# A change to a kernel

A Trainium2 kernel in raw Bass. Each change is traced through the code before it is run; then its result is given, and at the end why.

## The inputs

The reference program's inputs, by name, type and shape:

~~~text
x: float32 [1, 256, 256]
ctx_1024: float32 [1, 4096, 256]
fside_Bx16xSxS2_0: float32 [1, 16, 256, 4096]
mask_Bx16xSxS2_bk1: bool [1, 16, 256, 4096]
mask_Bx1x1xS2_ff0: float32 [1, 1, 1, 4096]
L0_xattn_Wq: float32 [1024, 256]
L0_xattn_bq: float32 [1024]
L0_xattn_Wk: float32 [1024, 256]
L0_xattn_bk: float32 [1024]
L0_xattn_Wv: float32 [1024, 256]
L0_xattn_bv: float32 [1024]
L0_xattn_Wo: float32 [256, 1024]
L0_xattn_bo: float32 [256]
L0_attn_w_kv_down: float32 [256, 128]
L0_attn_w_kv_up: float32 [128, 2048]
L0_attn_w_q: float32 [256, 1024]
L0_attn_w_out: float32 [1024, 256]
L0_ffn_U1: float32 [256, 64]
L0_ffn_V1: float32 [64, 1024]
L0_ffn_b1: float32 [1024]
L0_ffn_U2: float32 [1024, 64]
L0_ffn_V2: float32 [64, 256]
L0_ffn_b2: float32 [256]
L1_xattn_cq_w: float32 [256, 256]
L1_xattn_cq_b: float32 [256]
L1_xattn_ck_w: float32 [256, 256]
L1_xattn_ck_b: float32 [256]
L1_xattn_cv_w: float32 [256, 256]
L1_xattn_cv_b: float32 [256]
L1_xattn_co_w: float32 [256, 256]
L1_xattn_co_b: float32 [256]
L1_xattn_co_g: float32 [256]
L1_xattn_co_be: float32 [256]
L1_xattn_sq_w: float32 [256, 256]
L1_xattn_sq_b: float32 [256]
L1_xattn_sk_w: float32 [256, 256]
L1_xattn_sk_b: float32 [256]
L1_xattn_sv_w: float32 [256, 256]
L1_xattn_sv_b: float32 [256]
L1_xattn_so_w: float32 [256, 256]
L1_xattn_so_b: float32 [256]
L1_xattn_so_g: float32 [256]
L1_xattn_so_be: float32 [256]
L1_xattn_fi_w: float32 [256, 1024]
L1_xattn_fi_b: float32 [1024]
L1_xattn_fo_w: float32 [1024, 256]
L1_xattn_fo_b: float32 [256]
L1_xattn_fo_g: float32 [256]
L1_xattn_fo_be: float32 [256]
L1_attn_Wq: float32 [128, 128]
L1_attn_Wk: float32 [128, 128]
L1_attn_Wv: float32 [128, 128]
L1_attn_Wo: float32 [256, 128]
L1_attn_bo: float32 [256]
L1_ffn_switch_w: float32 [256, 8]
L1_ffn_switch_b: float32 [8]
L1_ffn_w1: float32 [8, 256, 1024]
L1_ffn_b1: float32 [8, 1024]
L1_ffn_w2: float32 [8, 1024, 256]
L1_ffn_b2: float32 [8, 256]
~~~

## The kernel

This version passes the check below. Parts that the changes do not touch are left out, as marked.

~~~python
from contextlib import ExitStack
import numpy as np
import concourse.bass as bass
from concourse import mybir
F32 = mybir.dt.float32
F32R = mybir.dt.float32r
U8 = mybir.dt.uint8
ALU = mybir.AluOpType
ACT = mybir.ActivationFunctionType
AX = mybir.AxisListType
P = 128
TOK = 256
QT = TOK // P
CH = 256
# ... lines 15 to 18 left out
FT = FF // P
EXPERTS = 8
BANK = 512
CHUNKS = KEYS // BANK
KT = KEYS // P
PIECES = 4
PIECE = KEYS // PIECES
EPS = 1e-5
TINY = 2.0**-60
D0, D1, DL = 64, 16, 8
COLS, NCOLS = {}, 0
# ... lines 30 to 33 left out
ROWS, LATE = {}, {}
for _rows, _names in ((ROWS, (("xv", 1024), ("xo", CH), ("f2", CH), ("cv", CH))),
                      (LATE, (("co_b", CH), ("co_g", CH), ("co_be", CH), ("so_b", CH), ("so_g", CH),
                              ("so_be", CH), ("fo_b", CH), ("fo_g", CH), ("fo_be", CH), ("lo", CH),
                              ("switch", EXPERTS), ("rank", EXPERTS)))):
    _at = 0
    for _name, _n in _names:
        _rows[_name] = _at, _n
        _at += _n
NROWS, NLATE = (sum(n for _, n in r.values()) for r in (ROWS, LATE))
# ... lines 44 to 49 stand in the diff
    TURNS = 4
    QK = 2 + CHUNKS
    def __init__(self, first_fill):
        self.first_fill = first_fill
        self.f0 = first_fill + self.QK
        v, t = KT // 2, 2 * CHUNKS
        self.at = {"v": 0, "t0": v, "qk": v + t}
        self.at["t1"] = self.at["qk"] + self.QK
        self.at["t2"] = self.at["t1"] + t
        self.at["next"] = self.at["t3_last"] = self.at["t2"] + t
        self.at["t3"] = self.at["next"] + self.QK
        self.per_turn = self.at["t3"] + t
        self.end_fill = self.f0 + (self.TURNS - 1) * self.per_turn + self.at["t3_last"] + t
    def fill(self, g, what, k=0):
        return g * self.per_turn + (self.f0 + self.at[what] + k)
# ... lines 65 to 78 left out
def program(nc, a):
    ctx = ExitStack()
    with ctx:
        starts = {}
        def sbuf(name, shape):
            tensor = ctx.enter_context(nc.sbuf_tensor(name + "_sb", shape, F32))
            starts[name] = nc.sbuf_base - 4 * int(np.prod(shape[1:]))
            return tensor
        def rounded(name, arena, at, shape):
            return nc.alloc_sbuf_tensor_at(name + "_sb", [P, *shape], F32R, offset=starts[arena] + 4 * at)
# ... lines 89 to 92 left out
        f_oT0 = X0.end_fill
        f_hT1 = f_oT0 + 8
# ... lines 95 to 103 left out
        f_oT1 = f_v1 + KT // 2
        f_xT4 = f_oT1 + 1
# ... lines 106 to 112 left out
        w_arena = sbuf("w_arena", [P, 4 * KEYS])
        c_arena = sbuf("c_arena", [P, 2 * KEYS])
        k_arena = sbuf("k_arena", [P, 2 * KEYS])
        v_arena = sbuf("v_arena", [P, KT * 256])
        m_arena = sbuf("m_arena", [P, 2 * KEYS // 4])
        o_arena = sbuf("o_arena", [P, 2048])
        p_arena = sbuf("p_arena", [P, 2048])
        rows = sbuf("rows", [P, NROWS])
        cols = sbuf("cols", [P, NCOLS])
        ident = sbuf("ident", [P, P])
        fold = sbuf("fold", [P, 64])
        x = sbuf("x", [P, QT, CH])
        hT = sbuf("hT", [P, CT, TOK])
        q_arena = sbuf("q_arena", [P, 4 * TOK])
        q_whole0 = sbuf("q_whole0", [P, TOK])
        wq_stage = sbuf("wq_stage", [P, CT, P])
        wk_stage = sbuf("wk_stage", [P, CT, P])
        wv_stage = sbuf("wv_stage", [P, CT, 256])
        acc_sb = sbuf("acc_sb", [P, P])
        row_max = sbuf("row_max", [P, 2])
        no_key = sbuf("no_key", [P, 3, 2])
        exp_bias = sbuf("exp_bias", [P, QT, 2])
        piece_sum = sbuf("piece_sum", [P, 4, 2, PIECES])
        row_sum = sbuf("row_sum", [P, 4, 2])
        row_inv = sbuf("row_inv", [P, 4, 2])
        stats = sbuf("stats", [P, QT, 6])
        mean_var = sbuf("mean_var", [P, QT, 2])
        deviation = sbuf("deviation", [P, QT])
        q_bias = sbuf("q_bias", [P, 28])
        s_max = sbuf("s_max", [P, 4, QT])
        s_sum = sbuf("s_sum", [P, 4, QT])
# ... lines 144 to 149 stand in the diff
            if len(shape) == 1:
                return ap
            names = "abcd"[:len(shape)]
            return ap.rearrange(f"p ({' '.join(names)}) -> p {' '.join(names)}",
                                **{k: v for k, v in zip(names[1:], shape[1:])})
        side = view(w_arena, 0, QT, 2, KEYS)
        ctxT = view(c_arena, 0, CT, KEYS)
        keys_split = rounded("keys_split", "k_arena", 0, (2, KEYS))
        q_split = rounded("q_split", "q_arena", 0, (2, 2, TOK))
        values = view(v_arena, 0, KT, 256)
# ... lines 160 to 162 left out
        o_cross1, h = view(o_arena, 1024, QT, CH), view(o_arena, 1536, QT, CH)
# ... lines 164 to 198 left out
        def small_views(arena, at, s):
            v = {}
            for name, shape in (("qz", (HEADS, TOK)), ("kT", (s.groups, TOK)), ("v", (QT, s.width)),
                                ("p", (4, QT, TOK)), ("oT", (s.groups, TOK)), ("pT", (2, QT, TOK)),
                                ("masked", (2, QT, TOK) if s.causal else (1, 1))):
                if at + int(np.prod(shape)) > arena.shape[1]:
                    arena, at = k_arena, 0
                v[name] = view(arena, at, *shape)
                at += int(np.prod(shape))
# ... lines 208 to 213 left out
        def row(name):
            at, n = (ROWS if name in ROWS else LATE)[name]
            return (rows if name in ROWS else late)[:, at:at + n]
        def col(name, i=0):
            return cols[:, bass.ds(COLS[name][0] + i, 1)]
# ... lines 219 to 223 left out
        x_loaded, cols_loaded, ident_loaded, rows_loaded = map(sem, ("x_loaded", "cols_loaded", "ident_loaded", "rows_loaded"))
# ... lines 225 to 244 left out
        filled, drained = sem("filled"), sem("drained")
        scores_ready, scores_used = sem("scores_ready"), sem("scores_used")
        masked, bias_ready, exp_done = sem("masked"), sem("bias_ready"), sem("exp_done")
# ... lines 248 to 253 left out
        proj_done, x_updated = sem("proj_done"), sem("x_updated")
# ... lines 255 to 258 left out
        sp_passed, act_passed, dve_passed = sem("sp_passed"), sem("act_passed"), sem("dve_passed")
        (PROJ_X0, PROJ_A0, PROJ_F0, PROJ_C, PROJ_A1, PROJ_FI, PROJ_A2, PROJ_ROUTE) = range(8)
        PROJ_BANK = [ACC, BACK, BACK, ACC, BACK, ACC, BACK, ACC]
        LN_X0, LN_A0, LN_F0, LN_X1, LN_CO, LN_SO, LN_FO, LN_A2, LN_MOE = range(9)
        UP_X0, UP_A0, UP_F0, UP_CO, UP_SO, UP_FO, UP_A2 = range(7)
        block = ctx.enter_context(nc.Block())
        @block.sync
        def _(sp):
            def wait_then(sem_, value):
                sp.wait_ge(sem_, value)
                sp.sem_inc(sp_passed)
# ... lines 270 to 283 left out
            def load(dst, src, done):
                sp.dma_start(dst, src).then_inc(done, 16)
# ... lines 286 to 288 left out
            load(ident[:, :], a["ident"], ident_loaded)
            load(fold[:, :], a["fold"], ident_loaded)
            load(cols[:, :], a["cols"], cols_loaded)
# ... lines 292 to 300 left out
            def next_unit(g, u, last):
# ... lines 302 to 306 left out
                for i in range(PIECES):
                    wait_then(filled, X0.probs_fill(g, u, last, 2 * i + 1, 1) + 1)
                    load_side(u % 2, i, g * 2 + (u + 2) // 2)
            def turn(g, last):
                if not last:
                    wait_then(filled, X0.fill(g, "t0"))
                    load_wv(g + 1)
                next_unit(g, 0, last)
                if not last:
                    wait_then(filled, X0.fill(g, "qk", 2 + CHUNKS))
# ... lines 317 to 319 left out
                if not last:
                    wait_then(filled, X0.fill(g, "next", 2 + CHUNKS))
                    load_qk(a["x_wq"], a["x_wk"], g * 2 + 3)
                    next_unit(g, 3, last)
            wait_then(filled, X0.f0)
# ... lines 325 to 333 left out
            for dst, name in ((a0_down, "a_down"), (a0_q, "a_q"), (a0_k, "a_kup"), (a0_v, "a_vup"),
                              (a0_o, "a_out"), (f_U1, "f_U1"), (f_U2, "f_U2")):
                load(dst, tiled(name), w_block0)
# ... lines 337 to 340 left out
            wait_then(proj_done, PROJ_X0 + 1)
            load(mask_raw, a["key_mask"], key_mask_loaded)
            def load_q(n):
                at = n % PAIRS * P
                load((wk_stage, wq_stage)[n % 2][:, :, :], tiled("c_wq")[:, :, at:at + P], q_loaded[n % 2])
            wait_then(filled, f_k1 + CHUNKS)
            load_q(0)
            wait_then(filled, f_k1 + 2 * CHUNKS)
            load_q(1)
            wait_then(filled, f_v1 + KT // 2)
# ... lines 351 to 358 left out
            for dst, name in ((a2_q, "l_wq"), (a2_k, "l_wk"), (a2_v, "l_wv"), (a2_o, "l_wo"),
                              (switch_w, "switch_w")):
                load(dst, tiled(name), w_attn2)
            wait_then(values_copied, PAIRS + 1)
            for dst, name in ((a1_q, "s_wq"), (a1_k, "s_wk"), (a1_v, "s_wv"), (a1_o, "s_wo"),
                              (fi_w, "fi_w"), (fo_w, "fo_w")):
                load(dst, tiled(name), w_block1)
# ... lines 366 to 376 left out
            with sp.Fori(0, EXPERTS // 2 - 1) as i:
                for k in range(2):
                    wait_then(filled, i * (2 * FT) + (f_moe + (k + 1) * FT))
# ... lines 380 to 386 left out
        def _(pool):
            pool.wait_ge(proj_done, PROJ_X0 + 1)
            nc.gpsimd.memset(B0["qz"], 0.0).then_inc(q_zeroed, 1)
            def load_stack(n, i):
                at = slice(32 * (n % 4), 32 * (n % 4 + 1))
                keys = slice(i * PIECE, (i + 1) * PIECE)
                for b, part in enumerate((0, 1, 0)):
                    pool.dma_start(stack[n % 2][32 * b:32 * (b + 1), keys], key_parts[at, n // 4, part, keys]
# ... lines 395 to 405 left out
            pool.wait_ge(filled, f_v1 + KT // 2)
# ... lines 407 to 419 left out
                nc.gpsimd.tensor_copy(pair_values[:, n % 2, :, :, 0:D1],
                                      values[:, :, n * 2 * D1:(n + 1) * 2 * D1].rearrange("p k (j d) -> p k j d", j=2)
                                      ).then_inc(values_copied, 1)
            pool.wait_ge(normed1, PAIRS)
            nc.gpsimd.memset(B1["qz"], 0.0).then_inc(q_zeroed, 1)
        @block.scalar
        def _(act):
            def drain(f, dst, src=None, func=ACT.Copy, **kw):
                act.wait_ge(filled, f + 1)
# ... lines 429 to 435 stand in the diff
                for q in range(QT):
                    act.wait_ge(filled, f + q + 1)
                    act.sem_inc(act_passed)
                    nc.scalar.activation(q_whole0[:, q * P:(q + 1) * P], psum[:, 4 + q % 2, 0:P], ACT.Identity,
                                         bias=q_bias[:, bass.ds(m, 1)], scale=TINY * D0**-0.5).then_inc(drained, 1)
                act.wait_ge(drained, f + 2)
                for j in range(2):
                    own = slice(64 * j, 64 * (j + 1))
                    for part in range(2):
# ... lines 445 to 453 stand in the diff
                        for j in range(2):
                            own = slice(64 * j, 64 * (j + 1))
# ... lines 456 to 463 stand in the diff
                nc.scalar.activation(side[:, u % 2, j, keys], side[:, u % 2, j, keys], ACT.Exp,
                                     bias=exp_bias[:, u % 2, j:j + 1], scale=1.0 / TINY,
                                     accum_out=piece_sum[:, u, j, i:i + 1]).then_inc(exp_done, 1)
            def exps(g, u, ks=range(2 * PIECES)):
                for k in ks:
# ... lines 469 to 476 stand in the diff
                        nc.scalar.activation(probsT[:, t % 2, j, :, :],
                                             psum[:, 4 + j, :].rearrange("p (i q) -> p i q", i=4),
                                             ACT.Copy).then_inc(drained, 1)
                    if beside is not None and t >= CHUNKS // 2:
                        exps(g, beside, (t - CHUNKS // 2,))
                act.wait_ge(pv_done, g * 4 + (u + 1))
                nc.scalar.activation(acc_sb[:, :], psum[:, ACC, 0:P], ACT.Copy).then_inc(acc_copied, 1)
            def cross(X, n0):
                def turn(g, last):
                    for k in range(KT // 2):
                        act.wait_ge(filled, X.fill(g, "v", k) + 1)
                        nc.scalar.activation(values[:, 2 * k:2 * k + 2, :], psum[:, 4 + k % 2, :]
                                             .rearrange("p (k n) -> p k n", k=2), ACT.Copy).then_inc(drained, 1)
                        if k >= KT // 4:
                            exps(g, 0, (k - KT // 4,))
                    probs(g, 0, last)
                    q_k(X.fill(g, "qk"), g * 2 + 1, (g, 1))
# ... lines 494 to 510 stand in the diff
                    act.wait_ge(filled, f + 1)
                    for j in range(s.per):
                        sl = slice(j * s.slot, (j + 1) * s.slot)
                        bias = dict(bias=q_bias[sl, 24 + g:25 + g]) if s.index == 1 else {}
                        last = nc.scalar.activation(B["qz"][sl, g * s.per + j, :], ring(f)[sl, 0:TOK],
                                                    ACT.Identity if bias else ACT.Copy, scale=s.q_scale, **bias)
                    last.then_inc(drained, 1)
                for g in range(s.groups):
                    f = s.f_k + g
                    if s.index == 1:
                        drain(f, B["kT"][:, g, :], ring(f)[:, 0:TOK], ACT.Identity, bias=col("sk", g))
# ... lines 522 to 526 left out
                for i in range(HEADS + 3):
                    if i < HEADS:
                        act.wait_ge(sm_max, HEADS * s.index + i + 1)
                        for q in range(QT):
                            src = B["masked"][:, i % 2, q, :] if s.causal else psum[:, i % 4, q * TOK:(q + 1) * TOK]
                            nc.scalar.activation(B["p"][:, i % 4, q, :], src, ACT.Exp,
                                                 bias=s_max[:, i % 4, q:q + 1],
                                                 accum_out=s_sum[:, i % 4, q:q + 1]).then_inc(sm_exp, 1)
                    if i >= 3:
                        hd = i - 3
                        drain(s.f_t + hd, B["pT"][:, hd % 2, :, :],
                              ring(s.f_t + hd).rearrange("p (k q) -> p k q", k=QT))
            deviations(LN_X0)
            drain_hT(f_hT0)
            act.wait_ge(filled, 2)
            nc.scalar.activation(deviation[:, :], deviation[:, :], ACT.Copy).then_inc(drained, 1)
            act.wait_ge(q_bias_ready, 1)
            act.wait_ge(cols_loaded, 16)
            cross(X0, 0)
            for k in range(8):
                drain(f_oT0 + k, oT0[:, k, :], ring(f_oT0 + k)[:, 0:TOK])
            deviations(LN_A0)
            drain_hT(f_hT1)
            drain(f_lat, latT[:, 0, :], ring(f_lat)[:, 0:TOK])
            small(A0)
# ... lines 552 to 557 stand in the diff
            deviations(LN_X1)
            drain_hT(f_hT3)
            for m in range(2):
                for c in range(CHUNKS):
                    act.wait_ge(filled, f_k1 + m * CHUNKS + c + 1)
                    nc.scalar.activation(key_parts[:, m, 0, c * BANK:(c + 1) * BANK], ring(f_k1 + m * CHUNKS + c),
                                         ACT.Identity, bias=col("ck", m)).then_inc(keys_high, 1)
            def whole_queries(n):
                act.wait_ge(q_made, n + 1)
                if not isinstance(n, int) or n >= 1:
                    act.wait_ge(q_ready, n)
                act.sem_inc(act_passed)
                for j in range(2):
                    ins = nc.scalar.activation(q_next[:, j, :], q_psum, ACT.Identity, scale=col("pick", j),
                                               bias=q_bias[:, bass.ds(n * 2 + (8 + j), 1)])
# ... lines 573 to 578 left out
            def weigh_pair(n, par, first, last):
                for g in range(GROUPS):
                    act.wait_ge(st_ready, n * GROUPS + (g + 1))
                    if g == GROUPS - 1 and not last:
                        act.sem_inc(act_passed)
# ... lines 584 to 586 left out
                    nc.scalar.activation(probsT1[:, g % 2, :, :, :].rearrange("p i j q -> p i (j q)"),
                                         psum[:, 2 + 2 * (g % 2):4 + 2 * (g % 2), :], ACT.Exp).then_inc(st_exp, 1)
# ... lines 589 to 594 left out
            act.sem_inc(st_exp, 2)
# ... lines 596 to 602 left out
            with act.Fori(0, PAIRS // 2 - 1) as t:
                weigh_pair(t * 2 + 1, 1, False, False)
                weigh_pair(t * 2 + 2, 0, False, False)
            weigh_pair(PAIRS - 1, 1, False, True)
            act.wait_ge(probs_used, PAIRS * GROUPS)
            act.wait_ge(folded, PAIRS - 1)
            nc.scalar.activation(acc1_sb, psum[:, ACC, 0:TOK], ACT.Copy).then_inc(acc1_copied, 1)
            drain(f_oT1, hT[:, :, :], ring(f_oT1).rearrange("p (c t) -> p c t", c=CT))
            deviations(LN_CO)
            drain_hT(f_xT4)
# ... lines 613 to 618 stand in the diff
            deviations(LN_A2)
            drain_hT(f_hT6)
            small(A2)
            deviations(LN_MOE)
            drain_hT(f_hT7)
# ... lines 624 to 629 stand in the diff
                                     accum_out=s_sum[:, 0, q:q + 1]).then_inc(route_exp, 1)
            def hidden(k, f, e):
                for t in range(FT):
                    act.wait_ge(filled, f + t + 1)
                    act.sem_inc(act_passed)
                    nc.scalar.activation(moe_hT[k][:, t, :], psum[:, 4 + t % 2, 0:TOK], ACT.Gelu_apprx_tanh,
                                         bias=col("m1", e * FT + t)).then_inc(drained, 1)
            hidden(0, f_moe, 0)
            with act.Fori(0, EXPERTS // 2 - 1) as i:
                hidden(1, i * (2 * FT) + (f_moe + FT), i * 2 + 1)
# ... lines 640 to 642 left out
        def _(pe):
# ... lines 644 to 647 left out
            def transpose_tokens(f, src):
                fill(f)
                for c in range(CT):
                    for t in range(QT):
                        last = tr(ring(f)[:, c * TOK + t * P:c * TOK + (t + 1) * P], src[:, t, c * P:(c + 1) * P],
                                  ident[:, :])
                last.then_inc(filled, 1)
            def empty_fill(f):
                fill(f)
                tr(ring(f)[:, 0:P], ident[:, :], ident[:, :]).then_inc(filled, 1)
            def q_k_scores(f, m, g, u):
                pe.wait_ge(wqk_loaded, m * 32 + 32)
                for q in range(QT):
# ... lines 661 to 664 left out
                    last.then_inc(filled, 1)
                for ch in range(CHUNKS):
# ... lines 667 to 672 left out
                    last.then_inc(filled, 1)
                    if ch == 0:
                        pe.wait_ge(q_low0, m + 1)
                    else:
                        pe.wait_ge(drained, f + 2 + ch)
                        score_chunk(g, u, ch - 1)
                pe.wait_ge(drained, f + 2 + CHUNKS)
                score_chunk(g, u, CHUNKS - 1)
            def value_fill(f, k):
# ... lines 682 to 687 left out
                last.then_inc(filled, 1)
            def score_chunk(g, u, c):
                s = g * (4 * CHUNKS) + (u * CHUNKS + c)
                if not isinstance(s, int) or s >= 2:
                    pe.wait_ge(scores_used, s - 1)
                for j in range(2):
                    for part in range(2):
                        last = mm(psum[:, 2 * (c % 2) + j, :], q_split[:, j, part, (u % 2) * P:(u % 2 + 1) * P],
                                  keys_split[:, j, c * BANK:(c + 1) * BANK], start=part == 0, stop=part == 1)
                last.then_inc(scores_ready, 1)
            def back(n0, g, u):
                n = g * 4 + (n0 + u)
# ... lines 700 to 702 left out
                tr(psum[:, BACK, 0:P], acc_sb[:, :], ident[:, :]).then_inc(acc_back, 1)
            def weigh_values(X, n0, g, u, last, beside=()):
                def transposes(t):
                    for j in range(2):
                        f = X.probs_fill(g, u, last, t, j)
                        fill(f)
                        if t % 2 == 0:
                            pe.wait_ge(exp_done, g * (8 * PIECES) + (2 * PIECES * u + t + j + 1))
                        for i in range(4):
                            ins = tr(psum[:, 4 + j, i * P:(i + 1) * P],
                                     side[:, u % 2, j, (4 * t + i) * P:(4 * t + i + 1) * P], ident[:, :])
                        ins.then_inc(filled, 1)
                def products(t):
                    pe.wait_ge(drained, X.probs_fill(g, u, last, t, 1) + 1)
                    for i in range(4):
                        for j in range(2):
                            v = (2 * (u // 2) + j) * D0
                            kt = 4 * t + i
                            ins = mm(psum[64 * j:64 * j + D0, ACC, 0:P], values[:, kt, v:v + D0],
                                     probsT[:, t % 2, j, i, :], start=kt == 0, stop=kt == KT - 1)
                    if t == CHUNKS - 1:
                        ins.then_inc(pv_done, 1)
                transposes(0)
                if not isinstance(g, int) or g * 4 + n0 + u >= 1:
                    pe.wait_ge(acc_copied, g * 4 + (n0 + u))
                for t in range(CHUNKS):
# ... lines 729 to 736 stand in the diff
                    for k in range(KT // 2):
                        value_fill(X.fill(g, "v"), k)
                        if k >= KT // 4:
                            score_chunk(g, 1, k - KT // 4)
# ... lines 741 to 748 stand in the diff
                    if not last:
                        q_k_scores(X.fill(g, "next"), g * 2 + 2, g, 4)
                    back(n0, g, 2)
                    weigh_values(X, n0, g, 3, last)
                    back(n0, g, 3)
                q_k_scores(X.first_fill, 0, 0, 0)
                with pe.Fori(0, X.TURNS - 1) as g:
                    turn(g, False)
                turn(X.TURNS - 1, True)
            def small(s, kvT):
                s, B, wq, wk, wv, wo = SMALL_OPS[s.index]
                for g in range(s.groups):
# ... lines 761 to 765 left out
                    last.then_inc(filled, 1)
                for g in range(s.groups):
# ... lines 768 to 772 left out
                    last.then_inc(filled, 1)
                for k in range(QT * s.width // BANK):
# ... lines 775 to 779 left out
                    last.then_inc(filled, 1)
                pe.wait_ge(drained, s.f_v)
                base = HEADS * s.index
                for i in range(HEADS + 4):
# ... lines 784 to 793 left out
                    if 3 <= i < HEADS + 3:
# ... lines 795 to 798 left out
                        for k in range(QT):
                            for q in range(QT):
                                last = tr(ring(f)[:, k * TOK + q * P:k * TOK + (q + 1) * P],
                                          B["p"][:, hd % 4, q, k * P:(k + 1) * P], ident[:, :])
                        last.then_inc(filled, 1)
# ... lines 804 to 818 left out
            def project(lhs, rhs, which):
                n = rhs[0].shape[-1]
                for q in range(QT):
                    for k in range(len(lhs)):
                        last = mm(psum[:, PROJ_BANK[which], q * n:(q + 1) * n], lhs[k][:, q * P:(q + 1) * P], rhs[k],
                                  start=k == 0, stop=k == len(lhs) - 1)
                last.then_inc(proj_done, 1)
            def gelu_fills(f0, w, rhs, n):
                for t in range(FT):
# ... lines 828 to 831 left out
                    last.then_inc(filled, 1)
            pe.wait_ge(ident_loaded, 32)
# ... lines 834 to 839 left out
            for k in range(8):
                fill(f_oT0 + k)
                for t in range(QT):
                    last = tr(ring(f_oT0 + k)[:, t * P:(t + 1) * P], o_cross0[:, t, k * P:(k + 1) * P], ident[:, :])
                last.then_inc(filled, 1)
            pe.wait_ge(drained, f_oT0 + 8)
            pe.wait_ge(w_block0_o, 48)
            project([oT0[:, k, :] for k in range(8)], [xo_w[:, k, :] for k in range(8)], PROJ_X0)
# ... lines 848 to 854 left out
            last.then_inc(filled, 1)
# ... lines 856 to 863 left out
            last.then_inc(filled, 1)
# ... lines 865 to 870 left out
            last.then_inc(filled, 1)
# ... lines 872 to 877 left out
            for m, w in enumerate((wk_stage, wq_stage)):
                for ch in range(CHUNKS):
# ... lines 880 to 884 left out
                    last.then_inc(filled, 1)
# ... lines 886 to 904 left out
            def turn_maxima(n):
                pe.wait_ge(neg_ready, n + 1)
                for j in range(2):
                    for q in range(QT):
                        last = tr(psum[0:2, 0, j * TOK + q * P:j * TOK + (q + 1) * P], neg_parts[:, q, j, :], ident[:, :])
# ... lines 910 to 920 left out
            def sum_values(n, par, g):
# ... lines 922 to 926 left out
                for i in range(2):
                    for j in range(2):
                        at = 32 * (2 * j + i)
                        ins = mm(psum[at:at + 32, ACC, 0:TOK], pair_values[:, par, 2 * g + i, j, :],
                                 probsT1[:, g % 2, i, j, :], start=g == 0, stop=g == GROUPS - 1,
                                 tile_position=(0, at))
# ... lines 933 to 969 left out
            for k in range(KT // 2):
# ... lines 971 to 977 left out
                last.then_inc(filled, 1)
# ... lines 979 to 994 left out
            transpose_tokens(f_oT1, o_cross1)
            pe.wait_ge(drained, f_oT1 + 1)
            pe.wait_ge(w_co, 16)
            project([hT[:, c, :] for c in range(CT)], [co_w[:, c, :] for c in range(CT)], PROJ_C)
# ... lines 999 to 1020 left out
            def hidden(k, f, loads):
                pe.wait_ge(w1_loaded[k], loads)
                for t in range(FT):
# ... lines 1024 to 1027 left out
                    last.then_inc(filled, 1)
            def output(k, f, added, loads):
                pe.wait_ge(w2_loaded[k], loads)
                pe.wait_ge(drained, f)
                if added is not None:
# ... lines 1033 to 1050 left out
        def _(dve):
            v = nc.vector
            links = [0]
            def link(ins):
                links[0] += 1
                ins.then_inc(link_sem, 1)
                dve.wait_ge(link_sem, links[0])
            def norm(src, dst, ln):
                for t in range(QT):
                    ins = v.bn_stats(stats[:, t, :], src[:, t, :])
                link(ins)
                for t in range(QT):
                    ins = v.bn_aggr(mean_var[:, t, :], stats[:, t, :])
                link(ins)
                v.tensor_scalar(mean_var[:, :, 1], mean_var[:, :, 1], EPS, None, ALU.add).then_inc(ln_var, 1)
                dve.wait_ge(ln_dev, ln + 1)
                link(v.reciprocal(deviation[:, :], deviation[:, :]))
                for t in range(QT):
                    ins = v.tensor_scalar(dst[:, t, :], src[:, t, :], mean_var[:, t, 0:1], deviation[:, t:t + 1],
                                          ALU.subtract, ALU.mult)
                ins.then_inc(ln_done, 1)
# ... lines 1072 to 1083 stand in the diff
                    dve.wait_ge(x_updated, up + 1)
                else:
                    link(ins)
            def affine(g, b, up):
                link(v.tensor_tensor(h[:, :, :], h[:, :, :], both(g), ALU.mult))
                v.tensor_tensor(h[:, :, :], h[:, :, :], both(b), ALU.add).then_inc(x_updated, 1)
                dve.wait_ge(x_updated, up + 1)
            def cross(X, n0, o, bias_row):
                per_unit = 3
                def low_queries0(m):
                    dve.wait_ge(q_high0, m + 1)
                    for j in range(2):
                        own, other = slice(64 * j, 64 * (j + 1)), slice(64 * (1 - j), 64 * (2 - j))
                        for part, to in ((0, other), (1, own)):
                            ins = v.tensor_tensor(q_split[to, j, part, :], q_whole0[own, :], q_split[own, j, 0, :],
                                                  ALU.subtract)
                    ins.then_inc(q_low0, 1)
                def low_keys0(m, c):
                    for j in range(2):
                        own, other = slice(64 * j, 64 * (j + 1)), slice(64 * (1 - j), 64 * (2 - j))
                        dve.wait_ge(keys_high0, m * (2 * CHUNKS) + (2 * c + j + 1))
                        dve.sem_inc(dve_passed)
                        ins = v.scalar_tensor_tensor(
                            out=keys_split[other, j, c * BANK:(c + 1) * BANK], in0=psum[own, 4 + c % 2, :],
                            scalar=cols[own, bass.ds(m + COLS["xk"][0], 1)],
                            in1=keys_split[own, j, c * BANK:(c + 1) * BANK], op0=ALU.add, op1=ALU.subtract)
                    ins.then_inc(drained, 1)
                def unit(g, u, tile=None):
                    q = u % 2
                    n = g * 4 + (n0 + u)
                    c0 = g * (4 * per_unit) + u * per_unit
                    if tile is not None:
                        low_queries0(tile)
                        low_keys0(tile, 0)
                    for c in range(CHUNKS):
                        if tile is not None and c + 1 < CHUNKS:
# ... lines 1120 to 1123 left out
                        dve.wait_ge(scores_ready, g * (4 * CHUNKS) + ((n0 + u) * CHUNKS + c + 1))
                        v.tensor_tensor(chunk, psum[:, 2 * (c % 2):2 * (c % 2) + 2, :], chunk, ALU.mult
                                        ).then_inc(scores_used, 1)
                    dve.wait_ge(scores_used, g * (4 * CHUNKS) + (n0 + u + 1) * CHUNKS)
                    dve.wait_ge(mask_loaded, g * 64 + 16 * (n0 + u + 1))
                    dve.sem_inc(dve_passed)
# ... lines 1130 to 1143 left out
                    v.scalar_tensor_tensor(out=exp_bias[:, q, :], in0=row_max[:, :], scalar=-1.0 / TINY,
                                           in1=no_key[:, 2, :], op0=ALU.mult, op1=ALU.add).then_inc(bias_ready, 1)
                def normalise(g, u):
                    n = g * 4 + (n0 + u)
                    dve.wait_ge(exp_done, g * (8 * PIECES) + 2 * PIECES * (u + 1))
                    v.tensor_reduce(row_sum[:, u, :], piece_sum[:, u, :, :], AX.X, ALU.add).then_inc(norm_link, 1)
# ... lines 1150 to 1153 left out
                    for j in range(2):
                        at = (g * 4 + (2 * (u // 2) + j)) * D0
                        ins = v.scalar_tensor_tensor(
                            out=o[:, u % 2, bass.ds(at, D0)], in0=psum[:, BACK, 64 * j:64 * j + D0],
                            scalar=row_inv[:, u, j:j + 1], in1=bias_row[:, bass.ds(at, D0)],
                            op0=ALU.mult, op1=ALU.add)
# ... lines 1160 to 1172 left out
                with dve.Fori(0, X.TURNS - 1) as g:
                    turn(g, False)
                turn(X.TURNS - 1, True)
            def small(s, v_bias):
# ... lines 1177 to 1179 left out
                for i in range(HEADS + 4):
                    if i < HEADS:
                        dve.wait_ge(sm_scores, base + i + 1)
                        scores = psum[:, i % 4, :].rearrange("p (q k) -> p q k", q=QT)
                        if s.causal:
                            if i >= 2:
                                dve.wait_ge(sm_exp, 2 * (base + i - 1))
                            v.tensor_tensor(B["masked"][:, i % 2, :, :], scores, causal, ALU.add).then_inc(sm_masked, 1)
                            dve.wait_ge(sm_masked, i + 1)
                            scores = B["masked"][:, i % 2, :, :]
                        v.tensor_reduce(s_max[:, i % 4, :], scores, AX.X, ALU.max, negate=True).then_inc(sm_max, 1)
                    if 2 <= i < HEADS + 2:
                        hd = i - 2
                        dve.wait_ge(sm_exp, 2 * (base + hd + 1))
                        link(v.reciprocal(s_inv[:, hd % 4, :], s_sum[:, hd % 4, :]))
# ... lines 1195 to 1199 left out
                    if hd >= 0 and hd % s.per == s.per - 1:
                        g = hd // s.per
                        dve.wait_ge(sm_pv, ot + g + 1)
                        if v_bias:
                            v.tensor_scalar(B["oT"][:, g, :], psum[:, ACC + g % 2, 0:TOK], col(v_bias, g), None,
                                            ALU.add).then_inc(sm_out, 1)
                        else:
                            v.tensor_copy(B["oT"][:, g, :], psum[:, ACC + g % 2, 0:TOK]).then_inc(sm_out, 1)
            v.memset(acc_sb[:, :], 0.0)
            dve.wait_ge(cols_loaded, 16)
            for at, name, scale in ((0, "xq", TINY * D0**-0.5), (8, "cq", D1**-0.5), (24, "sq", D1**-0.5)):
                n = COLS[name][1]
                ins = v.tensor_scalar(q_bias[:, at:at + n], cols[:, COLS[name][0]:COLS[name][0] + n], scale, None, ALU.mult)
            ins.then_inc(q_bias_ready, 1)
# ... lines 1214 to 1220 stand in the diff
            add_projection(PROJ_A0, None, x[:, :, :], x[:, :, :], UP_A0)
            norm(x, h, LN_F0)
            add_projection(PROJ_F0, row("f2"), x[:, :, :], x[:, :, :], UP_F0)
            norm(x, h, LN_X1)
            dve.wait_ge(key_mask_loaded, 16)
            link(v.memset(ones[96:128, :], 1.0))
            for b in range(2):
                ins = v.tensor_copy(stack[b][96:128, :].rearrange("p (c k) -> p c k", c=CHUNKS),
                                    ones[96:128, :].unsqueeze(1).to_broadcast([32, CHUNKS, BANK]))
            link(ins)
            link(v.tensor_copy(mask_parts[:, 0, :], mask_raw))
            v.tensor_tensor(mask_parts[:, 1, :], mask_raw, mask_parts[:, 0, :], ALU.subtract).then_inc(mask_split, 1)
            for m in range(2):
                for c in range(CHUNKS):
                    dve.wait_ge(keys_high, m * CHUNKS + c + 1)
                    v.scalar_tensor_tensor(out=key_parts[:, m, 1, c * BANK:(c + 1) * BANK],
                                           in0=ring(f_k1 + m * CHUNKS + c), scalar=col("ck", m),
                                           in1=key_parts[:, m, 0, c * BANK:(c + 1) * BANK],
                                           op0=ALU.add, op1=ALU.subtract).then_inc(drained, 1)
                    if m == 0:
                        dve.wait_ge(drained, f_k1 + c + 1)
                        dve.sem_inc(keys_low)
            dve.wait_ge(drained, f_v1)
            dve.sem_inc(keys_low)
# ... lines 1245 to 1248 left out
            def low_queries(n):
                dve.wait_ge(q_rounding, n + 1)
                dve.sem_inc(dve_passed)
                v.tensor_tensor(q_next[64:96, :, :], q_next[64:96, :, :], q_rounded[64:96, :, :], ALU.subtract
                                ).then_inc(q_split_done, 1)
            def maxima(n, steps):
                for s in steps:
                    dve.wait_ge(look_ready, n * STEPS + (s + 1))
                    v.tensor_reduce(pair_max[:, s // 2 % 2, s % 2, s // 4:s // 4 + 1], psum[:, s % 2, :], AX.X, ALU.max
                                    ).then_inc(look_used, 1)
            def place_maxima(n, par):
                dve.wait_ge(look_used, (n + 1) * STEPS)
                pair_linked(v.tensor_reduce(neg_max, pair_max, AX.X, ALU.max, negate=True), n, 1)
# ... lines 1262 to 1267 left out
            def normalise_pair(n):
# ... lines 1269 to 1275 left out
                at = ROWS["cv"][0]
                v.tensor_tensor(o_cross1[:, :, bass.ds(n * 2 * D1, 2 * D1)], scaled.rearrange("p q j d -> p q (j d)"),
                                rows[:, bass.ds(n * 2 * D1 + at, 2 * D1)].unsqueeze(1).to_broadcast([P, QT, 2 * D1]),
                                ALU.add).then_inc(normed1, 1)
            def attend_pair(n, par, first):
                at = [sum(LOOKS[:6]), sum(LOOKS[:QUERIES_AT + 4])]
                maxima(n + 1, range(at[0]))
                if not first:
                    normalise_pair(n - 1)
                maxima(n + 1, range(at[0], at[1]))
                low_queries(n + 2)
                maxima(n + 1, range(at[1], STEPS))
                place_maxima(n + 1, 1 - par)
            low_queries(0)
            low_queries(1)
            maxima(0, range(STEPS))
            place_maxima(0, 0)
            attend_pair(0, 0, True)
            with dve.Fori(0, PAIRS // 2 - 1) as t:
                attend_pair(t * 2 + 1, 1, False)
                attend_pair(t * 2 + 2, 0, False)
# ... lines 1297 to 1303 stand in the diff
            add_projection(PROJ_A1, row("so_b"), h[:, :, :], h[:, :, :], None)
            norm(h, h, LN_SO)
            affine(row("so_g"), row("so_be"), UP_SO)
            add_projection(PROJ_FI, row("fo_b"), h[:, :, :], h[:, :, :], None)
            norm(h, h, LN_FO)
            affine(row("fo_g"), row("fo_be"), UP_FO)
            link(v.tensor_tensor(x[:, :, :], x[:, :, :], h[:, :, :], ALU.add))
            norm(x, h, LN_A2)
            small(A2, None)
            add_projection(PROJ_A2, row("lo"), x[:, :, :], x[:, :, :], UP_A2)
            norm(x, h, LN_MOE)
            dve.wait_ge(proj_done, PROJ_ROUTE + 1)
            logits = psum[:, PROJ_BANK[PROJ_ROUTE], 0:QT * EXPERTS].rearrange("p (q e) -> p q e", q=QT)
            link(v.tensor_tensor(route[:, :, 0, :], logits,
                                 row("switch").unsqueeze(1).to_broadcast([P, QT, EXPERTS]), ALU.add))
            v.tensor_reduce(s_max[:, 0, :], route[:, :, 0, :], AX.X, ALU.max, negate=True).then_inc(sm_max, 1)
            dve.wait_ge(sm_max, HEADS * 3 + 1)
            for q in range(QT):
                ins = v.tensor_scalar(route[:, q, 2, :], route[:, q, 0, :], s_max[:, 0, q:q + 1], 0.0,
                                      ALU.add, ALU.is_equal)
            link(ins)
            link(v.tensor_tensor(route[:, :, 3, :], route[:, :, 2, :],
                                 row("rank").unsqueeze(1).to_broadcast([P, QT, EXPERTS]), ALU.mult))
            link(v.tensor_reduce(s_inv[:, 1, :], route[:, :, 3, :], AX.X, ALU.max))
            for q in range(QT):
                ins = v.tensor_scalar(route[:, q, 4, :], route[:, q, 3, :], s_inv[:, 1, q:q + 1], None, ALU.is_equal)
            link(ins)
            dve.wait_ge(route_exp, QT)
            link(v.reciprocal(s_inv[:, 0, :], s_sum[:, 0, :]))
            for q in range(QT):
                ins = v.tensor_scalar(coef[:, q, :], route[:, q, 4, :], s_inv[:, 0, q:q + 1], None, ALU.mult)
            link(ins)
            dve.wait_ge(b2_loaded, 16)
            v.sem_inc(moe_added, 2)
            def add_expert(k, e, done):
                dve.wait_ge(moe_y, done)
                v.tensor_tensor(h[:, :, :], psum[:, ACC + k, :].rearrange("p (q c) -> p q c", q=QT),
                                b2_rows[:, bass.ds(e, 1), :].to_broadcast([P, QT, CH]), ALU.add).then_inc(moe_link, 1)
                dve.wait_ge(moe_link, done)
                for q in range(QT):
                    ins = v.scalar_tensor_tensor(out=x[:, q, :], in0=h[:, q, :], scalar=coef[:, q, bass.ds(e, 1)],
                                                 in1=x[:, q, :], op0=ALU.mult, op1=ALU.add)
# ... lines 1346 to 1359 left out
def head_bias(b):
    out = np.zeros((P, HEADS), b.dtype)
    for head in range(HEADS):
        for block in range(3):
            at = 32 * block + D1 * (head % 2)
            out[at:at + D1, head] = b[head * D1:(head + 1) * D1]
# ... lines 1366 to 1373 left out
def laid_out(i):
    g = {k: np.asarray(w) for k, w in i.items()}
    pads = lambda b, d: padded(b.reshape(1, -1), d, 32)[0]
    cols = {"xq": tiles(g["L0_xattn_bq"]), "xk": tiles(g["L0_xattn_bk"]), "f1": tiles(g["L0_ffn_b1"]),
# ... lines 1378 to 1381 left out
    rows = {"xv": g["L0_xattn_bv"], "xo": g["L0_xattn_bo"], "f2": g["L0_ffn_b2"], "cv": g["L1_xattn_cv_b"],
# ... lines 1383 to 1386 left out
    out = {
        "x": g["x"][0], "ctxT": g["ctx_1024"][0].T, "side": g["fside_Bx16xSxS2_0"][0],
        "mask": g["mask_Bx16xSxS2_bk1"][0], "key_mask": g["mask_Bx1x1xS2_ff0"].reshape(P, KEYS // P),
        "ident": np.eye(P, dtype=np.float32),
        "fold": np.kron(np.eye(2), np.tile(np.eye(32), (2, 1))).astype(np.float32), "causal": causal,
        "cols": np.concatenate([cols[k] for k in COLS], 1),
# ... lines 1393 to 1420 left out
~~~

## The check

Each version is built for the chip and then run in the instruction-level simulator with its race detector on. The run must end, and the outputs must be finite and agree with the reference within bounds. A version can fail by a data race, a semaphore race, a deadlock, NaN or inf, wrong values, a read of memory that it has not written, or a refusal by the build. The simulator fills memory that was never written with NaN and refuses most reads of bytes that still belong to an earlier tile. The race detector takes semaphore waits and drains, with what follows from them, as order. Queue order serves between TensorE's matmuls and transposes, except in the row-tile case below; on another engine it does not order a compute instruction's write after an earlier compute instruction's read, whatever the distance. It also counts as data races, when nothing orders them, two engines on one PSUM bank and 32-partition quadrant, reads included; two matmuls from different row tiles of one tiling mode into one bank and quadrant; and two Pool instructions in which different Q7 cores both read or both write the same 16 partitions, the cores being counted from each operand's start partition. A wait on an engine's compute instruction covers its earlier compute instructions. Most reads of SBUF or PSUM bytes last written under another tensor's name are refused, padding included.

## Change 1, to the kernel above

~~~diff
--- before.py
+++ after.py
@@ -44,6 +44,7 @@
 PAIRS = HEADS // 2
 GROUPS = KT // 2
 STEPS = 4 * CHUNKS
+EXPS_BEHIND = 2
 QUERIES_AT = 7
 LOOKS = [3, 2, 2, 2, 3, 2, 2, 2, 3, 2, 2, 2, 3, 2, 0, 0]
 class Weighted:
@@ -144,6 +145,7 @@
         s_inv = sbuf("s_inv", [P, 4, QT])
         route = sbuf("route", [P, QT, 5, EXPERTS])
         coef = sbuf("coef", [P, QT, EXPERTS])
+        idle_out = sbuf("idle_out", [P, 1])
         def view(arena, at, *shape):
             n = int(np.prod(shape))
             ap = arena[:, at:at + n]
@@ -429,7 +431,11 @@
                 nc.scalar.activation(dst, src, func, **kw).then_inc(drained, 1)
             def drain_hT(f):
                 drain(f, hT[:, :, :], ring(f).rearrange("p (c t) -> p c t", c=CT))
+            def bring(func):
+                nc.scalar.activation(idle_out[:, :], cols[:, 0:1], func)
             def deviations(ln):
+                if ln > 0:
+                    bring(ACT.Sqrt)
                 act.wait_ge(ln_var, ln + 1)
                 nc.scalar.activation(deviation[:, :], mean_var[:, :, 1], ACT.Sqrt).then_inc(ln_dev, 1)
             def q_k(f, m, beside=None):
@@ -445,9 +451,7 @@
                         to = own if part == 0 else slice(64 * (1 - j), 64 * (2 - j))
                         ins = nc.scalar.activation(q_split[to, j, part, :], q_whole0[own, :], ACT.Copy)
                 ins.then_inc(q_high0, 1)
-                if beside is not None:
-                    act.wait_ge(bias_ready, beside[0] * 4 + (beside[1] + 1))
-                for c in range(CHUNKS + 2):
+                for c in range(CHUNKS + EXPS_BEHIND):
                     if c < CHUNKS:
                         act.wait_ge(filled, f + 2 + c + 1)
                         act.sem_inc(act_passed)
@@ -456,8 +460,11 @@
                             nc.scalar.activation(keys_split[own, j, c * BANK:(c + 1) * BANK], psum[own, 4 + c % 2, :],
                                                  ACT.Identity, bias=cols[own, bass.ds(m + COLS["xk"][0], 1)]
                                                  ).then_inc(keys_high0, 1)
-                    if beside is not None and c >= 2:
-                        exp_piece(beside[1], (c - 2) // 2, (c - 2) % 2)
+                    if beside is not None and c == EXPS_BEHIND:
+                        act.wait_ge(bias_ready, beside[0] * 4 + (beside[1] + 1))
+                        act.sem_inc(act_passed)
+                    if beside is not None and c >= EXPS_BEHIND:
+                        exp_piece(beside[1], (c - EXPS_BEHIND) // 2, (c - EXPS_BEHIND) % 2)
                 act.wait_ge(drained, f + 2 + CHUNKS)
             def exp_piece(u, i, j):
                 keys = slice(i * PIECE, (i + 1) * PIECE)
@@ -469,8 +476,10 @@
                     if k == 0:
                         act.wait_ge(bias_ready, g * 4 + (u + 1))
                     exp_piece(u, k // 2, k % 2)
-            def probs(g, u, last, beside=None):
+            def probs(g, u, last, beside=None, own=False):
                 for t in range(CHUNKS):
+                    if own and t % 2 == 0:
+                        exps(g, u, (t, t + 1))
                     for j in range(2):
                         f = X0.probs_fill(g, u, last, t, j)
                         act.wait_ge(filled, f + 1)
@@ -494,17 +503,16 @@
                     probs(g, 1, last, 2)
                     exps(g, 2, range(PIECES, 2 * PIECES))
                     probs(g, 2, last)
-                    if last:
-                        exps(g, 3)
-                    else:
+                    if not last:
                         q_k(X.fill(g, "next"), g * 2 + 2, (g, 3))
-                    probs(g, 3, last)
+                    probs(g, 3, last, own=last)
                 q_k(X.first_fill, 0)
                 with act.Fori(0, X.TURNS - 1) as g:
                     turn(g, False)
                 turn(X.TURNS - 1, True)
             def small(s):
                 s, B = SMALL_OPS[s.index][:2]
+                bring(ACT.Exp)
                 act.wait_ge(q_zeroed, 1 if s.index == 0 else 2)
                 for g in range(s.groups):
                     f = s.f_q + g
@@ -552,6 +560,7 @@
             deviations(LN_F0)
             drain_hT(f_hT2)
             drain(f_p, lowT[0:64, :], ring(f_p)[0:64, 0:TOK])
+            bring(ACT.Gelu_apprx_tanh)
             for k in range(FT):
                 drain(f_g0 + k, gT0[:, k, :], ring(f_g0 + k)[:, 0:TOK], ACT.Gelu_apprx_tanh, bias=col("f1", k))
             drain(f_q, low2T[0:64, :], ring(f_q)[0:64, 0:TOK])
@@ -613,6 +622,7 @@
             small(A1)
             deviations(LN_SO)
             drain_hT(f_xT5)
+            bring(ACT.Gelu)
             for k in range(FT):
                 drain(f_g1 + k, gT1[:, k, :], ring(f_g1 + k)[:, 0:TOK], ACT.Gelu, bias=col("fi", k))
             deviations(LN_FO)
@@ -624,6 +634,7 @@
             for f in range(f_hT7 + 1, f_moe):
                 act.wait_ge(filled, f + 1)
                 nc.scalar.activation(deviation[:, :], deviation[:, :], ACT.Copy).then_inc(drained, 1)
+            bring(ACT.Exp)
             act.wait_ge(sm_max, HEADS * 3 + 1)
             for q in range(QT):
                 nc.scalar.activation(route[:, q, 1, :], route[:, q, 0, :], ACT.Exp, bias=s_max[:, 0, q:q + 1],
@@ -729,8 +740,8 @@
                     if t + 1 < CHUNKS:
                         transposes(t + 1)
                     products(t)
-                    if CHUNKS - 3 <= t < CHUNKS - 3 + len(beside):
-                        score_chunk(g, u + 2, beside[t - (CHUNKS - 3)])
+                    if CHUNKS // 2 <= t < CHUNKS // 2 + len(beside):
+                        score_chunk(g, u + 2, beside[t - CHUNKS // 2])
             def cross(X, n0):
                 def turn(g, last):
                     pe.wait_ge(wv_loaded, g * 16 + 16)
@@ -741,8 +752,8 @@
                     weigh_values(X, n0, g, 0, last)
                     q_k_scores(X.fill(g, "qk"), g * 2 + 1, g, 2)
                     back(n0, g, 0)
-                    weigh_values(X, n0, g, 1, last, (0, 1))
-                    for c in range(2, CHUNKS):
+                    weigh_values(X, n0, g, 1, last, (0, 1, 2, 3))
+                    for c in range(4, CHUNKS):
                         score_chunk(g, 3, c)
                     back(n0, g, 1)
                     weigh_values(X, n0, g, 2, last)
@@ -1072,12 +1083,14 @@
                 dve.wait_ge(ln_done, ln + 1)
             def both(r):
                 return r.unsqueeze(1).to_broadcast([P, QT, CH])
-            def add_projection(which, bias, residual, dst, up):
-                dve.wait_ge(proj_done, which + 1)
+            def add_projection(which, bias, residual, dst, up, transposed=None):
                 y = psum[:, PROJ_BANK[which], :].rearrange("p (t c) -> p t c", t=QT)
                 if bias is not None:
-                    link(v.tensor_tensor(o_cross1[:, :, :], y, both(bias), ALU.add))
-                    y = o_cross1[:, :, :]
+                    if transposed is not None:
+                        dve.wait_ge(filled, transposed + 1)
+                    link(v.tensor_tensor(o_cross1[:, :, :], residual, both(bias), ALU.add))
+                    residual = o_cross1[:, :, :]
+                dve.wait_ge(proj_done, which + 1)
                 ins = v.tensor_tensor(dst, y, residual, ALU.add)
                 if up is not None:
                     ins.then_inc(x_updated, 1)
@@ -1214,7 +1227,7 @@
             dve.wait_ge(x_loaded, 16)
             norm(x, h, LN_X0)
             cross(X0, 0, o_cross0, row("xv"))
-            add_projection(PROJ_X0, row("xo"), x[:, :, :], x[:, :, :], UP_X0)
+            add_projection(PROJ_X0, row("xo"), x[:, :, :], x[:, :, :], UP_X0, f_oT0 + 7)
             norm(x, h, LN_A0)
             dve.wait_ge(w_block0_o, 48)
             small(A0, None)
@@ -1297,7 +1310,7 @@
             normalise_pair(PAIRS - 2)
             normalise_pair(PAIRS - 1)
             dve.wait_ge(late_loaded, 16)
-            add_projection(PROJ_C, row("co_b"), h[:, :, :], h[:, :, :], None)
+            add_projection(PROJ_C, row("co_b"), h[:, :, :], h[:, :, :], None, f_oT1)
             norm(h, h, LN_CO)
             affine(row("co_g"), row("co_be"), UP_CO)
             small(A1, "sv")
~~~

### Trace

1. Hunks in order.
   - `EXPS_BEHIND = 2` is a constant.
   - `idle_out` is a new [P, 1] fp32 SBUF tensor.
   - `bring(func)` adds an ACT instruction that reads `cols[:, 0:1]` and writes `idle_out`, with no semaphore. `deviations` calls it with Sqrt when `ln > 0`.
   - `q_k` moves the `bias_ready` wait from before the chunk loop to `c == EXPS_BEHIND`.
   - `probs` gains `own`. The last turn's unit 3 exps are interleaved with its drains.
   - `small`, the gelu loops of `f_g0` and `f_g1` and the router get `bring` calls.
   - `weigh_values` starts its side scores at t = CHUNKS // 2, with four chunks beside unit 1.
   - `add_projection` adds bias to the residual in `o_cross1` before waiting on `proj_done`, with an optional `filled` wait.

2. Sizes first. `exps` uses 2 * PIECES = 8 pieces, and `cross` issues them for k from KT // 4 to KT // 2 - 1. So KT // 4 = 8, CHUNKS = 8 and KT = 32. `idle_out` is 4 bytes per partition before padding, so a space sum is not needed.

3. `q_k`: does dropping the early wait let ACT overwrite `keys_split` while old scores still read it? The write of chunk c follows `act.wait_ge(filled, f + 2 + c + 1)`. That fill comes from PE in `q_k_scores`, after all of unit 1's `score_chunk` calls (k = 8..15 gives chunks 0..7). Matmuls complete in program order, as the Trainium skill's TensorE page states, so the wait covers those reads. DVE's reads of the old `keys_split` end with `drained`, on which PE waited before scoring. For "next", PE scores chunks 4..7 of unit 3 before `back(g, 1)`, so the same line holds. The `filled` wait closes it.

4. `q_k` exps: c = 2 waits `bias_ready` and runs piece (0, 0); c = 3 gives (0, 1); c = 9 gives (3, 1). That is eight pieces, all after the wait. With `beside` None nothing runs. The wait has only moved later, past key drains that do not need the bias, so no new cycle appears.

5. `own` in the last turn: at t = 0 ACT runs exps k = 0, 1, the first waiting on `bias_ready`, then drains both banks. PE's `transposes(0)` needs `exp_done` offsets 1 and 2, which are those two. `transposes(2)` needs 3 and 4, issued by ACT at t = 2 after the drains of t = 1, which PE filled in `transposes(1)`. At t = 6, k = 6, 7 give 7 and 8. Each 1024-key piece serves two transposes of 512, and counts and pieces agree.

6. `weigh_values`: t = 4, 5, 6, 7 issue unit 3's chunks 0, 1, 2, 3, and the following loop covers 4..7, so each chunk is issued once. Chunk 2 (s = 32g + 26) waits `scores_used` ≥ 32g + 25, so DVE must have used unit 3's chunk 0. That needs side piece 0, which SP loads after unit 1's `transposes(1)`, already issued at t = 6. Chunk 3 needs chunk 1, from the same piece. Does DVE reach unit 3 before `normalise(g, 1)`? DVE's turn order is left out, but the earlier version also scored chunks 2..7 before `back(g, 1)`, and these need the same progress. No deadlock follows from printed lines.

7. `add_projection` at PROJ_X0: `o_cross1` is `view(o_arena, 1024, QT, CH)`. `o_cross0` appears to occupy the same arena (its view line is left out). DVE waits `filled` ≥ f_oT0 + 8, and PE's eighth transpose fill k = 7 raises it, so the reads are over. At PROJ_C the wait is f_oT1 + 1, raised by `transpose_tokens(f_oT1, o_cross1)`. Neither fill waits for this projection. The intermediate is published by `link`, and the final add has one PSUM input and one SBUF input, which is legal.

8. The calls without `transposed` (F0, A1, FI, A2) write `o_cross1` earlier than before. Its last printed reader is DVE's previous final add, which is ended by `link(ins)` or `x_updated`. Whether another view (`gT0`, `gT1`, or a small-attention buffer) lies on those bytes is in left-out lines, so nothing is concluded. The residuals `x` and `h` are complete through `x_updated` or `link`.

9. `bring` order: `cols` is loaded before any call, because ACT waits `cols_loaded` before `cross` and the first call is in LN_A0. Most pairs of writes to `idle_out` have a `filled` wait between them that follows an ACT increment. One pair does not: `deviations(LN_FO)` is followed directly by `deviations(LN_A2)`. Between these two writes stands only the LN_FO `ln_var` wait, and that increment does not depend on the first `bring`. This is a write after a write on one strict FIFO queue. The stated detector rule denies queue order for a write after a read and does not settle this case. It stays a possible race, late in the run.

10. `bring` values: what does Sqrt read? The instruction has no scale or bias, so it computes Sqrt of raw `cols[:, 0:1]`. `cols` is built by `np.concatenate([cols[k] for k in COLS], 1)`. The dict's printed order begins with `"xq": tiles(g["L0_xattn_bq"])`, a query bias; the order of `COLS` itself is left out. A signed bias column over 128 partitions would be expected to hold negative entries, and Sqrt of those is NaN. The other Sqrt reads variance plus EPS, which is positive, so this is the first Sqrt with no guard on sign. Exp and the gelus accept any sign.

11. Does that NaN reach an output? No printed line reads `idle_out`, so the results themselves would stay finite. But NaN on the way is counted as a failure form, and the write occurs at LN_A0, just after the first cross attention, on every schedule. Nothing such as an absolute value, a positive column or a zeroed source removes the sign.

12. Weighing: the pipeline rearrangements in steps 3 to 7 close. The arena aliasing in step 8 is unseen. Two suspicions remain, both about `bring`: Sqrt of a bias column, met first at `deviations(LN_A0)`, and the unordered pair of `idle_out` writes at LN_FO and LN_A2, met later and only possibly counted. The forecast is NaN on the way at the first added Sqrt. A pass remains possible if column 0 is not negative or if the scratch value is never inspected.

Verdict before the run: it produces NaN or inf (chance of passing: 39 in 100).

### Result

The version was refused by the build.

~~~text
AssertionError: Valid range for Sqrt on the Scalar Engine is [0.0, 3.32306998946229e35], got -1.2790236
~~~

## Trying a fix

Step 10 found this fault: -1.2790236 is below the 0.0 that Sqrt accepts, and the added Sqrt reads raw `cols[:, 0:1]`. A non-negative source is needed. `ident` serves every function. The unordered `idle_out` writes of step 9 get separate columns.

~~~diff
--- before.py
+++ after.py
@@ -146,5 +146,5 @@
         route = sbuf("route", [P, QT, 5, EXPERTS])
         coef = sbuf("coef", [P, QT, EXPERTS])
-        idle_out = sbuf("idle_out", [P, 1])
+        idle_out = sbuf("idle_out", [P, 2])
         def view(arena, at, *shape):
             n = int(np.prod(shape))
@@ -432,9 +432,9 @@
             def drain_hT(f):
                 drain(f, hT[:, :, :], ring(f).rearrange("p (c t) -> p c t", c=CT))
-            def bring(func):
-                nc.scalar.activation(idle_out[:, :], cols[:, 0:1], func)
+            def bring(func, at=0):
+                nc.scalar.activation(idle_out[:, at:at + 1], ident[:, 0:1], func)
             def deviations(ln):
                 if ln > 0:
-                    bring(ACT.Sqrt)
+                    bring(ACT.Sqrt, ln % 2)
                 act.wait_ge(ln_var, ln + 1)
                 nc.scalar.activation(deviation[:, :], mean_var[:, :, 1], ACT.Sqrt).then_inc(ln_dev, 1)
~~~

Column 0 of the identity holds only 0 and 1, in range for Sqrt, Exp and both gelus. PE waits for `ident_loaded` before its fills, and ACT has waited on those fills before the first `bring`. LN_FO and LN_A2 now write columns 0 and 1. The cost is 4 more bytes per partition. The main risk is the earlier `o_cross1` write, whose aliases are in left-out lines; a pass is more likely than not. Chance of passing: 70 in 100.

The patched version passed the check.

The run confirms that the 0-and-1 column of `ident` is accepted by every `bring`, and that the rest of the change passes with it; the patched version was not run on a chip. For the check the patch cures the fault and gives up no `bring` and no overlap. The separate columns for LN_FO and LN_A2 were not tested alone, so the run does not show that they were needed.

## Why change 1 failed

The deciding rule, that a Sqrt operand outside the stated range is refused, comes from the message, and it holds although nobody reads `idle_out`. Before the change, the only printed Sqrt took `mean_var[:, :, 1]`, a variance to which `EPS` had been added. In the printed lines `cols` served ACT as a bias or a scale, never as the operand of a Sqrt.

On a chip. The check refuses this version; what a chip would do with the operand is not shown. The build refuses this version, so no program exists and nothing reaches a chip.

The trace in hindsight. Step 10 found the place: "Sqrt of raw `cols[:, 0:1]`", with negative entries expected. The error begins in the same step, with "Sqrt of those is NaN"; step 11 turned this into "NaN on the way", and step 12 made it the forecast. They assumed that a negative operand is carried out to a NaN, and never asked whether the operand is accepted at all. The diff gave Sqrt a new operand, whose legality needed its own check. The printed code makes a negative operand likely, but the range is known only from the message.

Step 9 left a second suspicion: two writes of `idle_out`, at LN_FO and LN_A2, with no wait between that covers the first. No run reached a verdict on it: the failing version was refused at the first added Sqrt, before either write, and in the patched version `ln % 2` sends the two writes to different columns.

Step 12 allowed that the scratch value might be "never inspected"; it was the operand that was inspected.

To carry over. When a change adds an activation or gives one a new operand, check that its input lies in the function's valid range, as for Sqrt over a signed bias column. An out-of-range Sqrt operand is refused, whether or not the result is used.
